# Extra TensorE matmuls added around the attention regions of the pipelined main loop

A Trainium2 kernel in raw Bass, reviewed for correctness before it was run.

## The reference

~~~python
import numpy as np
import jax
import jax.numpy as jnp
def _softmax(x, axis=-1):
    return jax.nn.softmax(x, axis=axis)
def _gelu(x):
    return jax.nn.gelu(x, approximate=True)
def _silu(x):
    return jax.nn.silu(x)
def _sigmoid(x):
    return jax.nn.sigmoid(x)
def _layernorm(x, axis=-1, eps=1e-05):
    m = jnp.mean(x, axis=axis, keepdims=True)
    v = jnp.var(x, axis=axis, keepdims=True)
    return (x - m) / jnp.sqrt(v + eps)
def _scatter_add(tgt, idx, src, axis=0):
    return tgt.at[idx].add(src)
def _segment_sum(src, seg, n):
    return jax.ops.segment_sum(src, seg, n)
kernel_name = 'mk_metaformer_d2_conv_nhwc256_r4_7118b2'
def setup_inputs(seed: int=0):
    np.random.seed(seed)
    _w = jnp.asarray
    def _rec_inputs():
        import jax
        import jax.numpy as jnp
        _gk = jax.random.key(seed)
        x = -0.0002023 + 1 * jax.random.normal(jax.random.fold_in(_gk, 1), (8, 56, 56, 64), jnp.float32)
        return x
    x = _rec_inputs()
    def _L0_conv_setup():
        import jax, jax.numpy as jnp
        import numpy as np
        NH, NWIN, TOPK = (8, 7, 4)
        key = jax.random.key(seed)
        ks = jax.random.split(key, 7)
        B, H, W, C = (8, 56, 56, 64)
        return {'x': jax.random.normal(ks[0], (B, H, W, C), jnp.float32), 'qkv_w': jax.random.normal(ks[1], (3 * C, C), jnp.float32) * C ** (-0.5), 'qkv_b': jax.random.normal(ks[2], (3 * C,), jnp.float32) * 0.02, 'lepe_w': jax.random.normal(ks[3], (C, 1, 3, 3), jnp.float32) * 0.1, 'lepe_b': jax.random.normal(ks[4], (C,), jnp.float32) * 0.02, 'out_w': jax.random.normal(ks[5], (C, C), jnp.float32) * C ** (-0.5), 'out_b': jax.random.normal(ks[6], (C,), jnp.float32) * 0.02}
    _L0_conv_all = _L0_conv_setup()
    _L0_conv_in = {k: v for k, v in _L0_conv_all.items() if k in ('qkv_w', 'qkv_b', 'lepe_w', 'lepe_b', 'out_w', 'out_b')}
    del _L0_conv_all
    def _L0_ffn_setup():
        import jax, jax.numpy as jnp
        import numpy as np
        NUM_EXPERTS = 8
        TOP_K = 2
        B, S, D = (8, 2048, 64)
        def _moe(tokens, router_w, w1, b1, w2, b2):
            N = tokens.shape[0]
            E = router_w.shape[0]
            logits = tokens.astype(jnp.float32) @ router_w.astype(jnp.float32).T
            probs = jax.nn.softmax(logits, axis=-1)
            rw, re = jax.lax.top_k(probs, TOP_K)
            if TOP_K > 1:
                rw = rw / jnp.maximum(rw.sum(-1, keepdims=True), 1e-12)
            rw = rw.astype(tokens.dtype)
            combine = jnp.zeros((N, E), tokens.dtype).at[jnp.arange(N)[:, None], re].set(rw)
            out = tokens
            for e in range(E):
                h = jax.nn.gelu(tokens @ w1[e] + b1[e], approximate=False)
                y = h @ w2[e] + b2[e]
                out = out + combine[:, e:e + 1] * y
            return out
        key = jax.random.key(seed)
        ks = jax.random.split(key, 4)
        scale = 1.0 / np.sqrt(D).astype(np.float32)
        return {'input_embeddings': jax.random.normal(ks[0], (B, S, D), jnp.float32), 'router_w': jax.random.normal(ks[1], (NUM_EXPERTS, D), jnp.float32) * scale, 'w1': jax.random.normal(ks[2], (NUM_EXPERTS, D, D), jnp.float32) * scale, 'b1': jnp.zeros((NUM_EXPERTS, D), jnp.float32), 'w2': jax.random.normal(ks[3], (NUM_EXPERTS, D, D), jnp.float32) * scale, 'b2': jnp.zeros((NUM_EXPERTS, D), jnp.float32)}
    _L0_ffn_all = _L0_ffn_setup()
    _L0_ffn_in = {k: v for k, v in _L0_ffn_all.items() if k in ('router_w', 'w1', 'b1', 'w2', 'b2')}
    del _L0_ffn_all
    def _L1_conv_setup():
        import jax, jax.numpy as jnp
        import numpy as np
        H_CONST = 1.0
        def binarize(w, H=H_CONST):
            return jnp.where(w >= 0, H, -H).astype(w.dtype)
        key = jax.random.key(seed)
        k1, k2 = jax.random.split(key)
        x = jax.random.normal(k1, (32, 56, 56, 64), dtype=jnp.float32)
        kernel = jax.random.normal(k2, (3, 3, 64, 64), dtype=jnp.float32) * 0.05
        return {'x': x, 'kernel': kernel}
    _L1_conv_all = _L1_conv_setup()
    _L1_conv_in = {k: v for k, v in _L1_conv_all.items() if k in ('kernel',)}
    del _L1_conv_all
    def _L1_ffn_setup():
        import jax, jax.numpy as jnp
        import numpy as np
        B, T, D, H, E = (16, 1024, 64, 128, 8)
        key = jax.random.key(seed)
        ks = jax.random.split(key, 5)
        x = jax.random.normal(ks[0], (B, T, D), dtype=jnp.float32)
        gate_w = jax.random.normal(ks[1], (D, E), dtype=jnp.float32) * 0.02
        gate_b = jnp.zeros((E,), dtype=jnp.float32)
        W1 = jax.random.normal(ks[2], (E, D, H), dtype=jnp.float32) * 0.02
        b1 = jnp.zeros((E, H), dtype=jnp.float32)
        W2 = jax.random.normal(ks[3], (E, H, D), dtype=jnp.float32) * 0.02
        b2 = jnp.zeros((E, D), dtype=jnp.float32)
        return {'x': x, 'gate_w': gate_w, 'gate_b': gate_b, 'W1': W1, 'b1': b1, 'W2': W2, 'b2': b2}
    _L1_ffn_all = _L1_ffn_setup()
    _L1_ffn_in = {k: v for k, v in _L1_ffn_all.items() if k in ('gate_w', 'gate_b', 'W1', 'b1', 'W2', 'b2')}
    del _L1_ffn_all
    return {'x': x, 'L0_conv_qkv_w': _L0_conv_in['qkv_w'], 'L0_conv_qkv_b': _L0_conv_in['qkv_b'], 'L0_conv_lepe_w': _L0_conv_in['lepe_w'], 'L0_conv_lepe_b': _L0_conv_in['lepe_b'], 'L0_conv_out_w': _L0_conv_in['out_w'], 'L0_conv_out_b': _L0_conv_in['out_b'], 'L0_ffn_router_w': _L0_ffn_in['router_w'], 'L0_ffn_w1': _L0_ffn_in['w1'], 'L0_ffn_b1': _L0_ffn_in['b1'], 'L0_ffn_w2': _L0_ffn_in['w2'], 'L0_ffn_b2': _L0_ffn_in['b2'], 'L1_conv_kernel': _L1_conv_in['kernel'], 'L1_ffn_gate_w': _L1_ffn_in['gate_w'], 'L1_ffn_gate_b': _L1_ffn_in['gate_b'], 'L1_ffn_W1': _L1_ffn_in['W1'], 'L1_ffn_b1': _L1_ffn_in['b1'], 'L1_ffn_W2': _L1_ffn_in['W2'], 'L1_ffn_b2': _L1_ffn_in['b2']}
def reference(x, L0_conv_qkv_w, L0_conv_qkv_b, L0_conv_lepe_w, L0_conv_lepe_b, L0_conv_out_w, L0_conv_out_b, L0_ffn_router_w, L0_ffn_w1, L0_ffn_b1, L0_ffn_w2, L0_ffn_b2, L1_conv_kernel, L1_ffn_gate_w, L1_ffn_gate_b, L1_ffn_W1, L1_ffn_b1, L1_ffn_W2, L1_ffn_b2):
    import jax
    import jax.numpy as jnp
    def _L0_conv_ref(x, qkv_w, qkv_b, lepe_w, lepe_b, out_w, out_b):
        import jax, jax.numpy as jnp
        import numpy as np
        NH, NWIN, TOPK = (8, 7, 4)
        B, H, W, C = x.shape
        nh, nwin, topk = (NH, NWIN, TOPK)
        hd = C // nh
        rh, rw = (H // nwin, W // nwin)
        nreg, S = (nwin * nwin, rh * rw)
        scale = C ** (-0.5)
        xc = jnp.transpose(x, (0, 3, 1, 2))
        qkv = jnp.einsum('bchw,oc->bohw', xc, qkv_w) + qkv_b[None, :, None, None]
        q, k, v = jnp.split(qkv, 3, axis=1)
        def pool(t):
            t = t.reshape(B, C, nwin, rh, nwin, rw)
            return t.mean(axis=(3, 5))
        q_r = jax.lax.stop_gradient(pool(q)).transpose(0, 2, 3, 1).reshape(B, nreg, C)
        k_r = jax.lax.stop_gradient(pool(k)).reshape(B, C, nreg)
        a_r = q_r @ k_r
        idx_r = jax.lax.top_k(a_r, topk)[1]
        def g2s(t):
            t = t.reshape(B, nh, hd, nwin, rh, nwin, rw)
            return jnp.einsum('bmdhpwq->bmhwpqd', t).reshape(B, nh, nreg, S, hd)
        qs, ks_, vs = (g2s(q), g2s(k), g2s(v))
        rg = jnp.broadcast_to(idx_r[:, None], (B, nh, nreg, topk))
        bI = jnp.arange(B)[:, None, None, None]
        hI = jnp.arange(nh)[None, :, None, None]
        key_g = ks_[bI, hI, rg]
        val_g = vs[bI, hI, rg]
        TS = topk * S
        attn = jnp.einsum('bhnsd,bhnkd->bhnsk', qs * scale, key_g.reshape(B, nh, nreg, TS, hd))
        k2 = TS // 8
        score, index = jax.lax.top_k(attn, k2)
        vflat = val_g.reshape(B, nh, nreg, TS, hd)
        bI2 = jnp.arange(B)[:, None, None, None, None]
        hI2 = jnp.arange(nh)[None, :, None, None, None]
        nI2 = jnp.arange(nreg)[None, None, :, None, None]
        v_sel = vflat[bI2, hI2, nI2, index]
        a_g = jax.nn.softmax(score, axis=-1)
        out = jnp.einsum('bhnsk,bhnskd->bhnsd', a_g, v_sel)
        out = out.reshape(B, nh, nwin, nwin, rh, rw, hd)
        out = jnp.einsum('bmhwpqd->bmdhpwq', out).reshape(B, C, H, W)
        lepe = jax.lax.conv_general_dilated(v, lepe_w, (1, 1), 'SAME', feature_group_count=C) + lepe_b[None, :, None, None]
        out = out + lepe
        out = jnp.einsum('bchw,oc->bohw', out, out_w) + out_b[None, :, None, None]
        return jnp.transpose(out, (0, 2, 3, 1))
    def _L0_ffn_ref(input_embeddings, router_w, w1, b1, w2, b2):
        import jax, jax.numpy as jnp
        import numpy as np
        NUM_EXPERTS = 8
        TOP_K = 2
        B, S, D = (8, 2048, 64)
        def _moe(tokens, router_w, w1, b1, w2, b2):
            N = tokens.shape[0]
            E = router_w.shape[0]
            logits = tokens.astype(jnp.float32) @ router_w.astype(jnp.float32).T
            probs = jax.nn.softmax(logits, axis=-1)
            rw, re = jax.lax.top_k(probs, TOP_K)
            if TOP_K > 1:
                rw = rw / jnp.maximum(rw.sum(-1, keepdims=True), 1e-12)
            rw = rw.astype(tokens.dtype)
            combine = jnp.zeros((N, E), tokens.dtype).at[jnp.arange(N)[:, None], re].set(rw)
            out = tokens
            for e in range(E):
                h = jax.nn.gelu(tokens @ w1[e] + b1[e], approximate=False)
                y = h @ w2[e] + b2[e]
                out = out + combine[:, e:e + 1] * y
            return out
        b, s, d = input_embeddings.shape
        tokens = input_embeddings.reshape(b * s, d)
        return _moe(tokens, router_w, w1, b1, w2, b2).reshape(b, s, d)
    def _L1_conv_ref(x, kernel):
        import jax, jax.numpy as jnp
        import numpy as np
        H_CONST = 1.0
        def binarize(w, H=H_CONST):
            return jnp.where(w >= 0, H, -H).astype(w.dtype)
        Wb = binarize(kernel)
        out = jax.lax.conv_general_dilated(x, Wb, window_strides=(1, 1), padding='SAME', dimension_numbers=('NHWC', 'HWIO', 'NHWC'))
        return out
    def _L1_ffn_ref(x, gate_w, gate_b, W1, b1, W2, b2):
        import jax, jax.numpy as jnp
        import numpy as np
        B, T, D, H, E = (16, 1024, 64, 128, 8)
        Bb, Tt, Dd = x.shape
        Ee = gate_w.shape[1]
        xf = x.reshape(-1, Dd)
        N = xf.shape[0]
        logits = xf @ gate_w + gate_b
        probs = jax.nn.softmax(logits, axis=-1)
        top2_vals, top2_idx = jax.lax.top_k(probs, 2)
        cw = jnp.zeros((N, Ee), dtype=xf.dtype).at[jnp.arange(N)[:, None], top2_idx].add(top2_vals)
        def step(acc, params):
            w1, bb1, w2, bb2, we = params
            h = jax.nn.gelu(xf @ w1 + bb1, approximate=False)
            y = h @ w2 + bb2
            return (acc + we[:, None] * y, None)
        out, _ = jax.lax.scan(step, jnp.zeros_like(xf), (W1, b1, W2, b2, cw.T))
        return out.reshape(Bb, Tt, Dd)
    def _gn(v, G=32, eps=1e-05):
        B_, H_, W_, C_ = v.shape
        g = v.reshape(B_, H_, W_, G, C_ // G)
        m = jnp.mean(g, axis=(1, 2, 4), keepdims=True)
        s = jnp.var(g, axis=(1, 2, 4), keepdims=True)
        return ((g - m) / jnp.sqrt(s + eps)).reshape(v.shape)
    def _ln_c(v, eps=1e-06):
        m = jnp.mean(v, axis=-1, keepdims=True)
        s = jnp.var(v, axis=-1, keepdims=True)
        return (v - m) / jnp.sqrt(s + eps)
    def _ln_t(v, eps=1e-05):
        m = jnp.mean(v, axis=-1, keepdims=True)
        s = jnp.var(v, axis=-1, keepdims=True)
        return (v - m) / jnp.sqrt(s + eps)
    def _to_tokens(v):
        B_, H_, W_, C_ = v.shape
        return v.reshape(B_, H_ * W_, C_)
    def _from_tokens(t, like):
        return t.reshape(like.shape)
    x = x + _L0_conv_ref(_ln_c(x), L0_conv_qkv_w, L0_conv_qkv_b, L0_conv_lepe_w, L0_conv_lepe_b, L0_conv_out_w, L0_conv_out_b)
    t = _to_tokens(x)
    t = t + _L0_ffn_ref(_ln_t(t), L0_ffn_router_w, L0_ffn_w1, L0_ffn_b1, L0_ffn_w2, L0_ffn_b2)
    x = _from_tokens(t, x)
    x = x + _L1_conv_ref(_ln_c(x), L1_conv_kernel)
    t = _to_tokens(x)
    t = t + _L1_ffn_ref(_ln_t(t), L1_ffn_gate_w, L1_ffn_gate_b, L1_ffn_W1, L1_ffn_b1, L1_ffn_W2, L1_ffn_b2)
    x = _from_tokens(t, x)
    return x
_drawn_inputs = setup_inputs
def setup_inputs(seed=0):
    import zlib
    import numpy as np
    out = dict(_drawn_inputs(seed))
    spreads = {'L0_ffn_b1': (0.0, 0.336),
     'L0_ffn_b2': (0.0, 0.1),
     'L1_ffn_gate_b': (0.0, 2.0),
     'L1_ffn_b1': (0.0, 2.0),
     'L1_ffn_b2': (0.0, 2.0)}
    factors = {'L1_ffn_gate_w': 8.0, 'L1_ffn_W1': 8.0, 'L1_ffn_W2': 8.0}
    for name, (base, spread) in spreads.items():
        noise = np.random.default_rng([zlib.crc32(name.encode()), seed]).standard_normal(out[name].shape)
        drawn = base * np.exp(spread * noise) if base else spread * noise
        out[name] = jnp.asarray(drawn.astype(out[name].dtype))
    for name, factor in factors.items():
        out[name] = (out[name] * factor).astype(out[name].dtype)
    return out
~~~

## The kernel before

This version passed the check below.

Parts that the change does not touch are left out, as marked.

~~~python
import concourse.bass as bass
from concourse import mybir
from contextlib import ExitStack
F32 = mybir.dt.float32
U32 = mybir.dt.uint32
BF16 = mybir.dt.bfloat16
ALU = mybir.AluOpType
ACT = mybir.ActivationFunctionType
AX = mybir.AxisListType
B, H, W, C = 8, 56, 56, 64
NWIN = 7
REG = NWIN * NWIN
RH = H // NWIN
RTOK = RH * RH
NHEAD, HD, TOPK = 8, 8, 4
NKEY = TOPK * RTOK
KSEL = NKEY // 8
HP = NHEAD // 2
STRIP = RH * W
NSTRIP = B * NWIN
TILE, NT = 112, 4
NE = 8
PW = W + 2
NREG = B * REG
SLOTS = 2 * NWIN
TURNS = NSTRIP // 2
RING = 7
AHEAD = 5
GONE = -3.0e38
VH = 2 * HD
HQ = 4
GATHER = 16 * (2 * TOPK + 1)
def program(nc, x, out, w):
    ctx = ExitStack()
    with ctx:
        def sb(name, shape, dt=F32):
            return ctx.enter_context(nc.sbuf_tensor(name, shape, dt))
        def pb(name):
            return ctx.enter_context(nc.psum_tensor(name, [128, 512], F32))
        ahead = []
        def sem(name, start=0):
            s = ctx.enter_context(nc.semaphore(name))
# ... lines 43 to 51 left out
        def dram(name, shape, dt=F32):
            return nc.dram_tensor(name, shape, dt).ap()
# ... lines 54 to 69 left out
        zpadb = sb("zpadb", [C, B, PW], BF16)
        ident_b = sb("ident_b", [128, 128], BF16)
        sel_b = [sb(f"sel_b{n}", [128, g, 128], BF16) for n, g in ((0, NE // 2), (1, NE))]
        b2_b = [sb(f"b2_b{n}", [128, 3, C], BF16) for n in (0, 1)]
        b2_d = [sb(f"b2_d{n}", [128, C]) for n in (0, 1)]
# ... lines 75 to 131 left out
        s_ps = [pb("s_ps0"), pb("s_ps1")]
        pT_ps, o_ps, a_ps = pb("pT_ps"), pb("o_ps"), pb("a_ps")
        y_ps, h_ps, g_ps = pb("y_ps"), pb("h_ps"), pb("g_ps")
        passed = {e.engine: ctx.enter_context(nc.semaphore(f"passed_{n}")) for n, e in
# ... lines 136 to 229 left out
                dve.wait_ge(a_norm, s + 1)
                alone(dve)
                stats(dve, a_x[i], a_st[i], a_mv[i], a_bn, 4 * s, a_stat)
            if step == 5:
                dve.wait_ge(a_ev, 5 * s + 12)
                dve.wait_ge(a_out[i], 96 * tau + 80)
                dve.tensor_reduce(out=a_sum[i][:, :], in_=a_qk[i][:], op=ALU.add, axis=AX.X).then_inc(a_pool, 1)
        def pool_a(pool, tau, i, step):
            s = tau * 2 + i
            if step == 1:
                pool.wait_ge(a_stat, s + 1)
                alone(pool)
                rstd(pool, a_mv[i], a_rs[i], 1e-6, a_tmp, s, a_rstd)
                pool.wait_ge(a_rstd, s + 1)
                pool.wait_ge(a_ev, 5 * s + 1)
                alone(pool)
                normalise(pool, a_x[i], a_mv[i], a_rs[i], a_xn[i], a_sub, s + 1, a_norm)
        def pe_a(pe, tau, i, step):
            s = tau * 2 + i
            if step == 3:
                pe.wait_ge(a_norm, s + 3)
                alone(pe)
                to_channels(pe, a_xn[i], a_ps).then_inc(a_full, 1)
                pe.wait_ge(a_ev, 5 * s + 11)
                alone(pe)
                pe.matmul(a_ps[:, 0:STRIP], k["wqkv"][:, 0:128], a_xT[i][:, :], start=True, stop=True).then_inc(a_full, 1)
                pe.wait_ge(a_ev, 5 * s + 13)
                alone(pe)
            if step == 4:
                for n in range(NWIN):
                    last = pe.matmul(a_ps[0:RTOK, n * C:(n + 1) * C], a_xT[i][:, n * RTOK:(n + 1) * RTOK],
                                     k["wqkv"][:, 128:192], start=True, stop=True)
                last.then_inc(a_full, 1)
                pe.wait_ge(a_ev, 5 * s + 14)
                alone(pe)
                pe.matmul(a_ps[0:C, 0:STRIP], k["wqkv"][:, 128:192],
                          a_xT[i][:, :].rearrange("c (w h q) -> c h w q", w=NWIN, h=RH),
                          start=True, stop=True).then_inc(a_full, 1)
                pe.wait_ge(a_ev, 5 * s + 15)
                alone(pe)
        def act_a(act, tau, i, step):
            s = tau * 2 + i
            if step == 3:
                act.wait_ge(a_full, 4 * s + 1)
                act.activation(a_xT[i][0:C, :].rearrange("c (w h q) -> c h w q", w=NWIN, h=RH),
                               a_ps[0:C, 0:STRIP].rearrange("c (h w q) -> c h w q", h=RH, w=NWIN), ACT.Copy).then_inc(a_ev, 1)
                act.wait_ge(a_out[i], 96 * tau + 80)
                act.wait_ge(a_full, 4 * s + 2)
                act.wait_ge(a_pool, s + 1)
                act.activation(a_qk[i][:].rearrange("c w t -> c (w t)"), a_ps[:, 0:STRIP], ACT.Copy).then_inc(a_ev, 1)
                for h in range(HQ):
                    last = act.activation(a_qe[i][:, :, h, :], a_ps[0:C, 0:STRIP].rearrange("c (w t) -> c w t", w=NWIN),
                                          ACT.Copy, scale=k["head"][0:C, h:h + 1])
                last.then_inc(a_ev, 1)
            if step == 4:
                act.wait_ge(a_full, 4 * s + 3)
                act.activation(a_v[i][:].rearrange("t w c -> t (w c)"), a_ps[0:RTOK, 0:STRIP], ACT.Copy).then_inc(a_ev, 1)
                act.wait_ge(a_full, 4 * s + 4)
                act.activation(a_vT[i][:, :, 1:W + 1], a_ps[0:C, 0:STRIP].rearrange("c (h w) -> c h w", h=RH),
                               ACT.Copy).then_inc(a_ev, 1)
        def sp_t(sp, tau, i, step, full):
            s = tau * 2 + i
            if step == 0:
                b, _ = split(sp, s, NWIN)
                for j in range(2):
                    strips = TURNS if full else tau + (4, 3 + i)[j]
                    sp.wait_ge(a_out[j], 96 * strips + 80)
                    alone(sp)
                sp.wait_ge(t_ev, s + 1)
                sp.dma_start(t_q[i][:], qr_d[bass.ds(s, 1)].rearrange("a c w -> (a c) w")).then_inc(t_in[i], 16)
                sp.dma_start(t_k[i][:], kr_d[bass.ds(b, 1)].rearrange("a c w -> (a c) w")).then_inc(t_in[i], 16)
        def pe_t(pe, tau, i, step):
            s = tau * 2 + i
            if step == 1:
                pe.wait_ge(t_in[i], 32 * (tau + 1))
                alone(pe)
                pe.matmul(a_ps[0:NWIN, 0:REG], t_q[i][:, :], t_k[i][:, :], start=True, stop=True).then_inc(t_full, 1)
                pe.wait_ge(t_ev, s + 3)
                alone(pe)
        def act_t(act, tau, i, step):
            s = tau * 2 + i
            if step == 1:
                act.wait_ge(t_full, s + 1)
                act.wait_ge(t_idx, s + 1)
                act.activation(t_a[i][:, :], a_ps[0:NWIN, 0:REG], ACT.Copy).then_inc(t_ev, 1)
        def dve_t(dve, tau, i, step):
            s = tau * 2 + i
            if step == 2:
                dve.wait_ge(t_ev, s + 3)
                alone(dve)
                dve.max(out=t_v[i][:, :], in_=t_a[i][:, :]).then_inc(t_max, 1)
                dve.wait_ge(t_used, s + 1)
                dve.wait_ge(t_max, s + 1)
                alone(dve)
                dve.max_index(out=t_i[i][:, :], in_max=t_v[i][:, :], in_values=t_a[i][:, :]).then_inc(t_idx, 1)
        def sp_gather(sp, tau, r):
            reg, slot = tau * SLOTS + r, r % RING
            b, _ = split(sp, reg, REG)
            got, win = b_in[slot], r % NWIN
            if win == 0:
                sp.wait_ge(t_idx, tau * 2 + r // NWIN + 3)
                alone(sp)
            sp.wait_ge(b_pv, reg + 1)
            alone(sp)
            _, best = nc.values_load_multi_w_load_instructions(t_i[(r // NWIN) % 2][win:win + 1, 0:TOPK], engines=[sp.engine],
                                                               min_val=0, max_val=REG - 1)
            for j in range(TOPK):
                src = sp.snap(best[j] + b * REG)
                half = (j % 2) * RTOK
                sp.dma_start(b_k[slot][:, j, :], k_d[bass.ds(src, 1)].rearrange("a c t -> (a c) t")).then_inc(got, 16)
                sp.dma_start(b_v[slot][half:half + RTOK, j // 2, :], v_d[bass.ds(src, 1)].rearrange("a t c -> (a t) c")).then_inc(got, 16)
            sp.dma_start(b_q[slot][:].rearrange("c h t -> c (h t)"),
                         q_d[bass.ds(reg, 1)].rearrange("a c h t -> (a c) (h t)")).then_inc(got, 16)
            if win == NWIN - 1:
                sp.sem_inc(t_used, 1)
        def pe_scores(pe, tau, r):
            reg = tau * SLOTS + r
            pe.wait_ge(b_in[r % RING], GATHER * (tau * 2 + r // RING + 1))
            pe.wait_ge(b_sc, reg + 1)
            alone(pe)
            for t in range(2):
                for g in range(2):
                    part = slice(32 * g, 32 * g + 32)
                    last = pe.matmul(s_ps[g][:, t * NKEY:(t + 1) * NKEY],
                                     b_q[r % RING][part, 2 * t:2 * t + 2, :].rearrange("c h t -> c (h t)"),
                                     b_k[r % RING][part, :, :].rearrange("c j t -> c (j t)"), start=True, stop=True)
            last.then_inc(b_qk, 1)
        def act_scores(act, tau, r):
            reg = tau * SLOTS + r
            act.wait_ge(b_exp, reg + 1)
            act.wait_ge(b_qk, reg + 3)
            for g in range(2):
                last = act.activation(b_s[r % 2][:, 2 * g:2 * g + 2, :].rearrange("p t n -> p (t n)"), s_ps[g][:, :], ACT.Copy)
            last.then_inc(b_sc, 1)
        def dve_select(dve, tau, r):
            reg, p = tau * SLOTS + r, r % 2
            chain = b_chain
            dve.wait_ge(b_sc, reg + 2)
            dve.wait_ge(b_prob, reg + 1)
            alone(dve)
            rounds = KSEL // 8
            for rnd in range(rounds):
                src = b_s[p] if rnd == 0 else b_r[p]
                for t in range(HP):
                    if rnd:
                        dve.wait_ge(chain, (2 * rnd - 1) * HP + t + 1)
                        alone(dve)
                    top = dve.max(out=b_v8[p][:, t, 8 * rnd:8 * rnd + 8], in_=src[:, t, :])
                    if (rnd, t) == (rounds - 1, HP - 1):
                        top.then_inc(b_top, 1)
                    else:
                        top.then_inc(chain, 1)
                for t in range(HP):
                    if (rnd, t) == (rounds - 1, HP - 1):
                        dve.wait_ge(b_top, reg + 1)
                        alone(dve)
                    else:
                        dve.wait_ge(chain, 2 * rnd * HP + t + 1)
                    last = dve.match_replace(out=b_r[p][:, t, :], in_to_replace=b_v8[p][:, t, 8 * rnd:8 * rnd + 8],
                                             in_values=src[:, t, :], imm_value=GONE)
                    if rnd < rounds - 1:
                        last.then_inc(chain, 1)
            last.then_inc(b_sel, 1)
            dve.sem_clear(chain)
        def act_sum(act, tau, r):
            reg, p = tau * SLOTS + r, r % 2
            act.wait_ge(b_prob, reg + 1)
            act.wait_ge(b_top, reg + 1)
            act.activation(b_nm[p][:, :], b_v8[p][:, :, 0], ACT.Copy, scale=-1.0).then_inc(b_neg, 1)
            act.wait_ge(b_neg, reg + 1)
            for t in range(HP):
                last = act.activation(b_x8[:, t, :], b_v8[p][:, t, :], ACT.Exp, bias=b_nm[p][:, t:t + 1],
                                      accum_out=b_den[p][:, t:t + 1])
            last.then_inc(b_sum, 1)
        def act_exp(act, tau, r):
            p = r % 2
            for t in range(HP):
                last = act.activation(b_e[p][:, t, :], b_s[p][:, t, :], ACT.Exp, bias=b_nm[p][:, t:t + 1])
            last.then_inc(b_exp, 1)
        def pool_inverse(pool, tau, r):
            reg, p = tau * SLOTS + r, r % 2
            pool.wait_ge(b_sum, reg + 1)
            alone(pool)
            pool.tensor_tensor(out=b_rec[p][:, :], in0=b_den[p][:, :], in1=k["mone"][:, 0:HP], op=ALU.pow).then_inc(b_inv, 1)
        def pool_mask(pool, tau, r):
            reg, p = tau * SLOTS + r, r % 2
            pool.wait_ge(b_inv, reg + 1)
            alone(pool)
            pool.wait_ge(b_sel, reg + 1)
            alone(pool)
            for t in range(HP):
                last = pool.tensor_scalar(out=b_r[p][:, t, :], in0=b_r[p][:, t, :], scalar1=GONE, scalar2=b_rec[p][:, t:t + 1],
                                          op0=ALU.is_le, op1=ALU.mult)
            last.then_inc(b_msk, 1)
        def pool_prob(pool, tau, r):
            reg, p = tau * SLOTS + r, r % 2
            pool.wait_ge(b_msk, reg + 1)
            pool.wait_ge(b_exp, reg + 3)
            pool.tensor_tensor(out=b_e[p][:, :, :], in0=b_e[p][:, :, :], in1=b_r[p][:, :, :],
                               op=ALU.mult).then_inc(b_prob, 1)
        def pe_turn(pe, tau, r, half):
            reg, p = tau * SLOTS + r, r % 2
            if half == 0:
                pe.wait_ge(b_prob, reg + 3)
                alone(pe)
            pe.wait_ge(b_ptc, 2 * reg + half + 1)
            alone(pe)
            for t in range(2 * half, 2 * half + 2):
                for c in range(2):
                    col = (t % 2) * 256 + c * 128
                    last = pe.transpose(pT_ps[:, col:col + 128], b_e[p][:, t, c * 128:(c + 1) * 128], k["ident"][:, :])
            last.then_inc(b_pt, 1)
        def act_turn(act, tau, r, half):
            reg = tau * SLOTS + r
            if half == 0:
                act.wait_ge(b_pv, reg + 7)
            act.wait_ge(b_pt, 2 * reg + half + 1)
            act.activation(b_pT[half][:, :], pT_ps[:, :], ACT.Copy).then_inc(b_ptc, 1)
        def pe_values(pe, tau, r):
            reg = tau * SLOTS + r
            pe.wait_ge(b_att, reg + 1)
            alone(pe)
            for half in range(2):
                pe.wait_ge(b_ptc, 2 * reg + half + 2)
                alone(pe)
                for c in range(2):
                    for t in (2 * half, 2 * half + 1):
                        col = (t % 2) * 256 + c * 128
                        last = pe.matmul(o_ps[32 * t:32 * t + VH, 0:128], b_v[r % RING][:, c, t * VH:(t + 1) * VH],
                                         b_pT[half][:, col:col + 128], start=(c == 0), stop=(c == 1))
            last.then_inc(b_pv, 1)
        def act_values(act, tau, r):
            reg, i, win = tau * SLOTS + r, (r // NWIN) % 2, r % NWIN
            act.wait_ge(b_pv, reg + 8)
            act.activation(b_at[i][:, :, :, win * RH:(win + 1) * RH],
                           o_ps[:, 0:128].rearrange("c (j h q) -> c j h q", j=2, h=RH), ACT.Copy).then_inc(b_att, 1)
        UP, DOWN, TURN, TURNED, GATE, GATED, LOW, LOWED = 10, 20, 30, 31, 32, 33, 34, 35
        groups = (NE // 2, NE)
        w1, w2, b1 = (k["w1_0"], k["w1_1"]), (k["w2_0"], k["w2_1"]), (k["b1_0"], k["b1_1"])
        gate = (k["gate_0"], k["gate_1"])
        LOADS = (16 * 6, 16 * 4)
        def sp_c(sp, tau, i, step, layer, last):
            S, D = cs[layer], cb_[layer]
# ... lines 473 to 506 left out
        def pe_c(pe, tau, i, step, layer, other):
            S, O, D, G = cs[layer], cs[1 - layer], cb_[layer], groups[layer]
# ... lines 509 to 543 left out
            if step == GATE:
                pe.wait_ge(S["xT"], s + 1)
                alone(pe)
                for t in range(NT):
                    last = pe.matmul(a_ps[0:TILE, t * NE:(t + 1) * NE], D["xT"][:, t * TILE:(t + 1) * TILE], gate[layer][:, :],
                                     start=True, stop=True)
                last.then_inc(S["lg"], 1)
            if step == GATED:
                pe.wait_ge(S["lc"], s + 1)
                alone(pe)
            if step == 4:
                pe.wait_ge(S["cw"], s + 1)
                alone(pe)
                for t in range(NT):
                    last = pe.matmul(h_ps[0:3 * NE, t * TILE:(t + 1) * TILE], D["cw3"][:, t, :, :].rearrange("p a e -> p (a e)"),
                                     ident_b[0:TILE, 0:TILE], start=True, stop=True)
                last.then_inc(S["ct"], 1)
            if UP <= step < UP + G:
# ... lines 562 to 568 left out
                alone(pe)
                pe.matmul(bank[:, 0:STRIP], w1[layer][:, g, :], D["xT"][:, :], start=True, stop=True).then_inc(S["h"], 1)
                pe.wait_ge(S["cb"], n + 1)
                alone(pe)
                pe.matmul(g_ps[:, 0:STRIP], sel_b[layer][:, g, :], D["cwT"][:, :], start=True, stop=True).then_inc(S["h"], 1)
            if DOWN <= step < DOWN + G:
                g = step - DOWN
                if g == 0:
# ... lines 577 to 581 left out
                    for t in range(NT):
                        for part in range(3):
                            pe.matmul(y_ps[0:TILE, t * C:(t + 1) * C], D["cwT"][:, t * TILE:(t + 1) * TILE], b2_b[layer][:, part, :],
                                      start=(t == 0 and part == 0), stop=False, skip_group_check=True)
                pe.wait_ge(S["hc"], s * G + g + 1)
                alone(pe)
                for t in range(NT):
                    last = pe.matmul(y_ps[0:TILE, t * C:(t + 1) * C], D["h"][g % 2][:, t * TILE:(t + 1) * TILE],
                                     w2[layer][:, g, :], start=False, stop=(g == G - 1), skip_group_check=True)
                last.then_inc(S["used"], 1)
            if step == 8 and layer == 0:
                pe.wait_ge(S["part"], s + 2)
                alone(pe)
                for t in range(NT):
                    last = pe.matmul(g_ps[:, t * TILE:(t + 1) * TILE], c_x3[:, t, 0:2, :].rearrange("p a c -> p (a c)"),
                                     ident_b[0:TILE, 0:TILE], start=True, stop=True)
                last.then_inc(S["pt"], 1)
            if step == LOW:
                pe.wait_ge(S["pT"], 2 * s + 3)
                alone(pe)
                for t in range(NT):
                    last = pe.matmul(g_ps[0:C, t * TILE:(t + 1) * TILE], c_x3[:, t, 2, :], ident_b[0:TILE, 0:TILE], start=True, stop=True)
                last.then_inc(S["pt2"], 1)
            if step == LOWED:
                pe.wait_ge(S["pT"], 2 * s + 4)
                alone(pe)
        def act_c(act, tau, i, step, layer):
            S, D, G = cs[layer], cb_[layer], groups[layer]
# ... lines 610 to 650 left out
        def pool_c(pool, tau, i, step, layer):
            S, D, G = cs[layer], cb_[layer], groups[layer]
# ... lines 653 to 684 left out
        def dve_c(dve, tau, i, step, layer):
            S, D, G = cs[layer], cb_[layer], groups[layer]
# ... lines 687 to 774 left out
        B_START = 5 * SLOTS
        PLACES = dict(
# ... lines 777 to 798 left out
        Y_LAG = (4, 3)
# ... lines 800 to 803 left out
        B_TURNS = (B_START // SLOTS, B_START // SLOTS + TURNS)
        MARKS = sorted({B_TURNS[0], B_TURNS[0] + 1, B_TURNS[1] - 1, B_TURNS[1]} |
# ... lines 806 to 822 left out
                    args = (2 * lo + c + NWIN - 1 >= NSTRIP,)
                if stage in ("c0", "c1"):
                    args = (int(stage[1]),)
                    if name == "sp":
                        args += (2 * lo + c + 2 > NSTRIP,)
                    if name == "pe":
                        o = c + (-Y_LAG[0], Y_LAG[1])[args[0]]
                        o_there = 0 <= 2 * lo + o < NSTRIP
                        args += ((n * 2 + o) if o_there else None,)
                fs[stage[0]](eng, tau, i, step, *args)
        names = list(w)
        with nc.Block() as block:
            @block.sync
            def _(sp):
                for name in names:
                    sp.dma_start(k[name][:], w[name]).then_inc(w_in, 16)
                sp.wait_ge(w_pool, 1)
                for row in (0, PW - 1):
                    sp.dma_start(vpad_d[:, :, row, :].rearrange("b c w -> c b w"), zpad[:]).then_inc(pad_out, 16)
                    for part in range(3):
                        sp.dma_start(cpad_d[:, part * C:(part + 1) * C, row, :].rearrange("b c w -> c b w"),
                                     zpadb[:]).then_inc(pad_out, 16)
                sp.wait_ge(pad_out, 8 * 16)
                for s, start in ahead:
                    sp.sem_inc(s, start)
            @block.gpsimd
            def _(pool):
                pool.memset(zpad[:], 0.0)
                pool.memset(zpadb[:], 0.0).then_inc(w_pool, 1)
                for i in range(2):
                    pool.memset(a_vT[i][:], 0.0)
                pool.memset(c_hmp[:], 0.0)
                pool.memset(c_lop[:], 0.0)
            @block.vector
            def _(dve):
                xTs = a_xT + [cb_[0]["xT"], cb_[1]["xT"]]
                dve.memset(o_ps[:, :], 0.0)
                for d in cb_:
                    dve.memset(d["cwT"][:, :], 0.0)
                for xT in xTs:
                    last = dve.memset(xT[C:128, :], 0.0)
                last.then_inc(w_dve, 1)
                dve.wait_ge(w_dve, 1)
                for xT in xTs:
                    dve.memset(xT[C:C + 1, :], 1.0)
                dve.wait_ge(w_in, 16 * len(names))
                alone(dve)
                up, low = slice(0, C), slice(C, 128)
                for n, (half, tap) in enumerate([(up, dx) for dx in range(3)] + [(low, 3 + dx) for dx in range(3)] +
                                                [(up, 6), (low, 7), (up, 8)]):
                    dve.tensor_scalar(out=lepe_tap[half, (0, 1, 2, 0, 1, 2, 3, 3, 4)[n], :], in0=k["outT"][half, :],
                                      scalar1=k["lepe"][half, tap:tap + 1], scalar2=None, op0=ALU.mult)
                dve.tensor_copy(ident_b[:, :], k["ident"][:, :])
                steps = 1
                def link(ins):
                    nonlocal steps
                    steps += 1
                    ins.then_inc(w_dve, 1)
                    dve.wait_ge(w_dve, steps)
                link(dve.tensor_scalar(out=k["conv"][:, :, :], in0=k["conv"][:, :, :], scalar1=0.0, scalar2=None, op0=ALU.is_ge))
                link(dve.tensor_scalar(out=conv_tap[:, :, :], in0=k["conv"][:, :, :], scalar1=2.0, scalar2=-1.0, op0=ALU.mult, op1=ALU.add))
                dve.tensor_copy(conv_low[up, 0:3, :], conv_tap[up, 0:3, :])
                dve.tensor_copy(conv_low[low, 0:3, :], conv_tap[low, 3:6, :])
                dve.tensor_copy(conv_low[up, 3:6, :], conv_tap[up, 6:9, :])
                for n in (0, 1):
                    b2 = k[f"b2_{n}"]
                    dve.tensor_copy(sel_b[n][:, :, :], k[f"sel_{n}"][:, :, :])
                    link(dve.tensor_copy(b2_b[n][:, 0, :], b2[:, :]))
                    link(dve.tensor_tensor(out=b2_d[n][:, :], in0=b2[:, :], in1=b2_b[n][:, 0, :], op=ALU.subtract))
                    link(dve.tensor_copy(b2_b[n][:, 1, :], b2_d[n][:, :]))
                    link(dve.tensor_tensor(out=b2_b[n][:, 2, :], in0=b2_d[n][:, :], in1=b2_b[n][:, 1, :], op=ALU.subtract))
                dve.wait_ge(w_pe, 1)
                dve.tensor_tensor(out=out_bias[:, :], in0=a_ps[0:C, 0:1], in1=k["outb"][:, :], op=ALU.add)
            @block.tensor
            def _(pe):
                pe.wait_ge(w_in, 16 * len(names))
                alone(pe)
                pe.matmul(a_ps[0:C, 0:1], k["outT"][0:C, :], k["lepeb"][:, :], start=True, stop=True).then_inc(w_pe, 1)
        with nc.Block() as block:
            @block.sync
            def _(sp):
                def turn(n, lo):
                    b, first, last = n - B_TURNS[0], lo == B_TURNS[0], lo == B_TURNS[1] - 1
                    on = B_TURNS[0] <= lo < B_TURNS[1]
                    if first:
                        for r in range(AHEAD):
                            sp_gather(sp, b, r)
                    for r in range(SLOTS):
                        if on:
                            if r + AHEAD < SLOTS or not last:
                                sp_gather(sp, b, r + AHEAD)
                        steps(sp, "sp", n, lo, r, dict(a=sp_a, t=sp_t, c=sp_c), 0, 1)
                run(sp, turn)
                sp.wait_ge(cs[1]["out"], 16 * NSTRIP + 16)
                alone(sp)
                sp.wait_ge(cs[0]["out"], 16 * NSTRIP + 16)
                alone(sp)
                sp.wait_ge(cs[0]["pout"], 32 * NSTRIP + 32)
                alone(sp)
            @block.tensor
            def _(pe):
                fs = dict(a=pe_a, t=pe_t, c=pe_c)
                def turn(n, lo):
                    b, first, last = n - B_TURNS[0], lo == B_TURNS[0], lo == B_TURNS[1] - 1
                    on = B_TURNS[0] <= lo < B_TURNS[1]
                    if first:
                        pe_scores(pe, b, 0)
                        pe_scores(pe, b, 1)
                    for r in range(SLOTS):
                        before = on and (r >= 1 or not first)
                        steps(pe, "pe", n, lo, r, fs, 0, 0.2)
                        if before:
                            pe_turn(pe, b, r - 1, 0)
                        if on and (r + 2 < SLOTS or not last):
                            pe_scores(pe, b, r + 2)
                        if before:
                            pe_turn(pe, b, r - 1, 1)
                        steps(pe, "pe", n, lo, r, fs, 0.2, 0.4)
                        steps(pe, "pe", n, lo, r, fs, 0.4, 0.6)
                        if before:
                            pe_values(pe, b, r - 1)
                        steps(pe, "pe", n, lo, r, fs, 0.6, 1)
                    if last:
                        pe_turn(pe, b, SLOTS - 1, 0)
                        pe_turn(pe, b, SLOTS - 1, 1)
                        pe_values(pe, b, SLOTS - 1)
                run(pe, turn)
            @block.scalar
            def _(act):
                fs = dict(a=act_a, t=act_t, c=act_c)
                def turn(n, lo):
                    b, first, last = n - B_TURNS[0], lo == B_TURNS[0], lo == B_TURNS[1] - 1
                    on = B_TURNS[0] <= lo < B_TURNS[1]
                    if first:
                        act_scores(act, b, 0)
                        act_scores(act, b, 1)
                    for r in range(SLOTS):
                        before = on and (r >= 1 or not first)
                        if on:
                            act_sum(act, b, r)
                            act_exp(act, b, r)
                        steps(act, "act", n, lo, r, fs, 0, 0.2)
                        if before:
                            act_turn(act, b, r - 1, 0)
                        if on and (r + 2 < SLOTS or not last):
                            act_scores(act, b, r + 2)
                        if before:
                            act_turn(act, b, r - 1, 1)
                        steps(act, "act", n, lo, r, fs, 0.2, 0.4)
                        steps(act, "act", n, lo, r, fs, 0.4, 0.6)
                        if before:
                            act_values(act, b, r - 1)
                        steps(act, "act", n, lo, r, fs, 0.6, 1)
                    if last:
                        act_turn(act, b, SLOTS - 1, 0)
                        act_turn(act, b, SLOTS - 1, 1)
                        act_values(act, b, SLOTS - 1)
                run(act, turn)
            @block.vector
            def _(dve):
                def turn(n, lo):
                    b, first, last = n - B_TURNS[0], lo == B_TURNS[0], lo == B_TURNS[1] - 1
                    on = B_TURNS[0] <= lo < B_TURNS[1]
                    for r in range(SLOTS):
                        if on:
                            dve_select(dve, b, r)
                        steps(dve, "dve", n, lo, r, dict(a=dve_a, t=dve_t, c=dve_c), 0, 1)
                run(dve, turn)
            @block.gpsimd
            def _(pool):
                fs = dict(a=pool_a, c=pool_c)
                def turn(n, lo):
                    b, first, last = n - B_TURNS[0], lo == B_TURNS[0], lo == B_TURNS[1] - 1
                    on = B_TURNS[0] <= lo < B_TURNS[1]
                    for r in range(SLOTS):
                        if on:
                            pool_inverse(pool, b, r)
                            pool_mask(pool, b, r)
                        steps(pool, "pool", n, lo, r, fs, 0.2, 0.3)
                        steps(pool, "pool", n, lo, r, fs, 0.3, 0.5)
                        if on:
                            pool_prob(pool, b, r)
                        steps(pool, "pool", n, lo, r, fs, 0.5, 1)
                run(pool, turn)
def kernel(**inputs):
    import numpy as np
    import concourse.bacc as bacc
    from concourse.bass_utils import run_bass_kernel_spmd as run
    a = {n: np.asarray(v) for n, v in inputs.items()}
    f = np.float32
    lay = {}
    def full(v):
        return np.concatenate([v, np.zeros((128 - len(v),) + v.shape[1:], f)])
    lay["wqkv"] = full(np.concatenate([a["L0_conv_qkv_w"].T, a["L0_conv_qkv_b"][None, :]]))
    lay["outT"] = np.tile(a["L0_conv_out_w"].T, (2, 1))
    att = np.zeros((HP, 32, 2, C), f)
    for half in range(2):
        att[:, half * HD:(half + 1) * HD, half] = a["L0_conv_out_w"].T.reshape(HP, 2, HD, C)[:, half]
    lay["att"] = att.reshape(128, 2, C)
    lay["outb"] = a["L0_conv_out_b"].reshape(C, 1)
    lay["lepe"] = np.tile(a["L0_conv_lepe_w"].reshape(C, 9), (2, 1))
    lay["lepeb"] = a["L0_conv_lepe_b"].reshape(C, 1)
    lay["conv"] = np.tile(a["L1_conv_kernel"].reshape(9, C, C).transpose(1, 0, 2), (2, 1, 1))
    lay["gate_0"] = full(np.concatenate([a["L0_ffn_router_w"].T, np.zeros((1, NE), f)]))
    lay["gate_1"] = full(np.concatenate([a["L1_ffn_gate_w"], a["L1_ffn_gate_b"][None, :]]))
    lay["w1_0"] = full(a["L0_ffn_w1"].reshape(4, 2, C, C).transpose(2, 0, 1, 3).reshape(C, 4, 128))
    lay["b1_0"] = a["L0_ffn_b1"].reshape(4, 128).T
    lay["w2_0"] = a["L0_ffn_w2"].reshape(4, 128, C).transpose(1, 0, 2)
    lay["b2_0"] = full(np.tile(a["L0_ffn_b2"], (3, 1)))
    lay["w1_1"] = full(a["L1_ffn_W1"].transpose(1, 0, 2))
    lay["b1_1"] = a["L1_ffn_b1"].T
    lay["w2_1"] = a["L1_ffn_W2"].transpose(1, 0, 2)
    lay["b2_1"] = full(np.tile(a["L1_ffn_b2"], (3, 1)))
    rows = np.arange(128)
    lay["ident"] = np.eye(128, dtype=f)
    lay["head"] = ((rows // HD % HQ)[:, None] == np.arange(HQ)[None, :]).astype(f) * f(C ** -0.5)
    expert = np.arange(NE)
    expert3 = np.arange(3 * NE) % NE
    lay["sel_0"] = full((expert3[:, None, None] == 2 * np.arange(4)[None, :, None] + (rows // C)[None, None, :]).astype(f))
    lay["sel_1"] = full(np.broadcast_to((expert3[:, None, None] == expert[None, :, None]), (3 * NE, NE, 128)).astype(f))
    lay["iota"] = np.broadcast_to(expert.astype(f), (128, NE))
    lay["mhalf"] = np.full((128, NT), -0.5, f)
    lay["mone"] = np.full((128, NT), -1.0, f)
    nc = bacc.Bacc("TRN2", target_bir_lowering=False, num_devices=1)
    arrays = {"in_x": np.ascontiguousarray(a["x"])}
    x = nc.dram_tensor("in_x", a["x"].shape, F32, kind="ExternalInput").ap()
    w = {}
    for name, v in lay.items():
        v = np.ascontiguousarray(v)
        arrays["in_" + name] = v
        w[name] = nc.dram_tensor("in_" + name, v.shape, F32, kind="ExternalInput").ap()
    out = nc.dram_tensor("out_0", (B, H, W, C), F32, kind="ExternalOutput").ap()
    program(nc, x, out, w)
    r = run(nc, [arrays], core_ids=[0])
    return r.results[0]["out_0"]
~~~

## The change

The change aims to keep the matmul array busy while the pipelined turns wait on other engines, so that its clock stays at the full rate. A helper, `pe_keep`, issues dense bf16 matmuls from constants already in SBUF, 256 columns each. Their results go to columns 256 to 511 of `o_ps`, which no other code reads. Eight are issued after the score matmuls and eight at the end of each region's slot, whenever the attention stage is on.

~~~diff
--- before.py
+++ after.py
@@ -341,8 +341,11 @@
             sp.dma_start(b_q[slot][:].rearrange("c h t -> c (h t)"),
                          q_d[bass.ds(reg, 1)].rearrange("a c h t -> (a c) (h t)")).then_inc(got, 16)
             if win == NWIN - 1:
                 sp.sem_inc(t_used, 1)
+        def pe_keep(pe, n):
+            for _ in range(n):
+                pe.matmul(o_ps[:, 256:512], ident_b[:, :], sel_b[1][:, 0:2, :].rearrange("p e c -> p (e c)"), start=True, stop=True)
         def pe_scores(pe, tau, r):
             reg = tau * SLOTS + r
             pe.wait_ge(b_in[r % RING], GATHER * (tau * 2 + r // RING + 1))
             pe.wait_ge(b_sc, reg + 1)
@@ -934,15 +937,19 @@
                         if before:
                             pe_turn(pe, b, r - 1, 0)
                         if on and (r + 2 < SLOTS or not last):
                             pe_scores(pe, b, r + 2)
+                        if on:
+                            pe_keep(pe, 8)
                         if before:
                             pe_turn(pe, b, r - 1, 1)
                         steps(pe, "pe", n, lo, r, fs, 0.2, 0.4)
                         steps(pe, "pe", n, lo, r, fs, 0.4, 0.6)
                         if before:
                             pe_values(pe, b, r - 1)
                         steps(pe, "pe", n, lo, r, fs, 0.6, 1)
+                        if on:
+                            pe_keep(pe, 8)
                     if last:
                         pe_turn(pe, b, SLOTS - 1, 0)
                         pe_turn(pe, b, SLOTS - 1, 1)
                         pe_values(pe, b, SLOTS - 1)
~~~

## The check

The check is the build for the chip, then a run in the instruction-level simulator with its race detector on. The run must end, and the outputs must be finite and agree with the reference within bounds. The ways it can end:

A. it passes
B. a data race: two accesses to the same memory (SBUF, PSUM or DRAM) that nothing orders, a PSUM bank conflict among them
C. a semaphore race: a wait that different increments can meet, or an increment or clear that is not ordered with a wait and can change what the wait sees
D. deadlock or hang: instructions wait on each other for ever, whether the build finds the cycle, the simulator stops, or the run times out
E. NaN or inf turns up in an output or on the way
F. wrong values: finite, but they differ from the reference by more than the check allows
G. a read of memory that was never written or still holds another tile's data, or an access out of bounds
H. the build refuses the kernel: no space, an operand or instruction that the hardware rules do not allow, or a check of the builder such as low-precision accumulation
I. the chip stops the program with an error

## The review, before the run

**PSUM bank of `o_ps` (highest risk).** `pb` gives each tensor `[128, 512]` F32, which is 2 KiB per partition and exactly one bank. The kernel holds `s_ps` twice, then `pT_ps`, `o_ps`, `a_ps`, `y_ps`, `h_ps` and `g_ps`. All eight banks are therefore taken, and the filler has to share one.

ScalarE reads this bank in `act_values` through `o_ps[:, 0:128]`. The new matmuls write `o_ps[:, 256:512]` on all 128 partitions. The bytes are disjoint, but the bank and all four quadrants are the same. The Trainium skill's page "PSUM — Partial Sum Buffer" counts a TensorE write against a ScalarE read in one bank and quadrant as a collision even at disjoint columns.

The existing order runs both ways. `act_values` waits for `b_pv >= reg + 8`, and `pe_values` waits for `b_att >= reg + 1` before it writes the bank again. `pe_keep` contains no wait at all.

**Trace of the end-of-slot call, first attention turn, r = 1.**
- `pe_values(0)` raises `b_pv` from 7 to 8, and ScalarE starts its copy of 128 columns.
- TensorE runs whatever `steps(..., 0.6, 1)` holds, then issues eight 256-column matmuls at once.
- The copy takes about 0.3 µs. The fillers last about 0.9 µs warm or 1.7 µs cold, so real overlap is likely.
- The next wait on `b_att` is in `pe_values(1)`, in the following slot.

**Trace of the mid-slot call, r = 2.** The open question is whether an intermediate wait implies that `act_values(0)` has finished.
- `pe_turn(1, 0)` waits for `b_prob >= 4`, which needs `act_exp(1)`. ScalarE issues that at the head of slot 1, before `act_values(0)`.
- The same call waits for `b_ptc >= 3`, which is `act_turn(0, 1)`, also before `act_values(0)`.
- `pe_scores(4)` waits for `b_sc >= 5`, which is `act_scores(3)`, issued in slot 1 before `act_values(0)`.
- None of these orders the read before the write.

Waits inside `steps`, such as `a_ev` or `S["hc"]`, could order a particular slot if they need a ScalarE instruction issued after `act_values`. The placement table is not shown. There are 14 slots in each of 28 turns, and the convolution and FFN stages probably do not all run in the early turns. It is not credible that every slot holds such a wait.

**Accumulation bits.** `start=True` clears the bits of the whole bank, but no accumulation in `o_ps` is open across a call. `pe_values` opens with `start=(c == 0)` and closes with `stop=(c == 1)` in one uninterrupted sequence on the same engine. This is safe.

**Values.** Columns 0 to 127 are not written by the fillers, and nothing reads columns 256 to 511. The zeros memset into the unused rows of each quadrant stay in place. The outputs should be unaffected in value.

**Operands.** `ident_b` is `[128, 128]` bf16. `sel_b[1][:, 0:2, :]` flattens to 256 bf16 columns and is contiguous. The output is 256 fp32 columns inside one bank. Both sources are fully written in the setup block, before the main block starts. Safe.

**Semaphores and progress.** The helper neither waits nor increments, so no count changes and no new cycle can arise. TensorE only reaches later waits slightly later.

**Earlier writer.** VectorE's `dve.memset(o_ps[:, :], 0.0)` is in the setup block, ahead of the main block. Safe.

**Least trusted place.** The `pe_keep(pe, 8)` at the end of the slot, directly after `pe_values` has released ScalarE onto the same bank. A wait on `b_att` before each group would close it, at the price of some of the idle time the change hoped to fill. The remaining chance of a pass rests on a detector that compares only bytes.

Chances: A 14, B 79, C 1, D 1, E 1, F 1, G 1, H 1, I 1.
Forecast: B

## The result

The version failed with a data race.

~~~text
PsumBankConflict: PSUM bank conflict (core 0): Activation READ(o_ps) and the earlier PE WRITE(o_ps) both use PSUM bank 3, partitions 0-31, and nothing orders them: the earlier instruction is PE instruction #233 and engine Activation is only synchronized with PE instructions through #225. Two engines may not access one 2048-byte PSUM bank within the same 32-partition quadrant at the same time, reads included and whether or not their bytes overlap (here partitions 0-127 on PE and 0-127 on Activation): the bank is one single-ported RAM per partition and the hardware does not arbitrate. On trn2 the NEFF runs to completion and NRT reports TRAINIUM_NC_ERROR_TYPE_PSUM_COLLISION (NRT_EXEC_COMPLETED_WITH_ERR, code 1004), a colliding read can return corrupted data and a colliding Activation or DVE write is mostly dropped; measured for every pairing of a PE write, an Activation read or write and a DVE read or write in one block, clean across quadrants and across banks. Order the two with a semaphore wait, or put them on different banks. (neuron-cc's scheduler fences such pairs, in a pass concourse does not run; Tile serializes the accesses to each PSUM bank.)
Prior Instruction I-10007 :  PE Matmult out=[dt.float32@o_ps_set+256:[[512, 128], [1, 256]]] in=[dt.bfloat16@sel_b1_set:[[1024, 128], [1, 256]], dt.bfloat16@ident_b_set:[[128, 128], [1, 128]]] start_tensor_calc=True stop_tensor_calc=True tile_size=(128, 128) tile_position=(0, 0) 
Current Instruction I-21141 : ACT Activation wait:S[b_pv]>=9 out=[dt.float32@b_at0_set+8:[[896, 128], [56, 16], [1, 8]]] in=[dt.float32@o_ps_set:[[512, 128], [1, 128]], 0, 1, 0] func=ActivationFunctionType.Copy  update:S[b_att]++1
~~~

## The repair

A later version passed the same check. Against the failing version:

~~~diff
--- before.py
+++ after.py
@@ -336,21 +336,18 @@
             for j in range(TOPK):
                 src = sp.snap(best[j] + b * REG)
                 half = (j % 2) * RTOK
                 sp.dma_start(b_k[slot][:, j, :], k_d[bass.ds(src, 1)].rearrange("a c t -> (a c) t")).then_inc(got, 16)
                 sp.dma_start(b_v[slot][half:half + RTOK, j // 2, :], v_d[bass.ds(src, 1)].rearrange("a t c -> (a t) c")).then_inc(got, 16)
             sp.dma_start(b_q[slot][:].rearrange("c h t -> c (h t)"),
                          q_d[bass.ds(reg, 1)].rearrange("a c h t -> (a c) (h t)")).then_inc(got, 16)
             if win == NWIN - 1:
                 sp.sem_inc(t_used, 1)
-        def pe_keep(pe, n):
-            for _ in range(n):
-                pe.matmul(o_ps[:, 256:512], ident_b[:, :], sel_b[1][:, 0:2, :].rearrange("p e c -> p (e c)"), start=True, stop=True)
         def pe_scores(pe, tau, r):
             reg = tau * SLOTS + r
             pe.wait_ge(b_in[r % RING], GATHER * (tau * 2 + r // RING + 1))
             pe.wait_ge(b_sc, reg + 1)
             alone(pe)
             for t in range(2):
                 for g in range(2):
                     part = slice(32 * g, 32 * g + 32)
                     last = pe.matmul(s_ps[g][:, t * NKEY:(t + 1) * NKEY],
@@ -424,25 +421,34 @@
                 last = pool.tensor_scalar(out=b_r[p][:, t, :], in0=b_r[p][:, t, :], scalar1=GONE, scalar2=b_rec[p][:, t:t + 1],
                                           op0=ALU.is_le, op1=ALU.mult)
             last.then_inc(b_msk, 1)
         def pool_prob(pool, tau, r):
             reg, p = tau * SLOTS + r, r % 2
             pool.wait_ge(b_msk, reg + 1)
             pool.wait_ge(b_exp, reg + 3)
             pool.tensor_tensor(out=b_e[p][:, :, :], in0=b_e[p][:, :, :], in1=b_r[p][:, :, :],
                                op=ALU.mult).then_inc(b_prob, 1)
+        def pe_keep(pe, ps, n):
+            for _ in range(n):
+                pe.matmul(ps[:, 0:256], ident_b[:, :], sel_b[1][:, 0:2, :].rearrange("p e c -> p (e c)"), start=True, stop=True)
         def pe_turn(pe, tau, r, half):
             reg, p = tau * SLOTS + r, r % 2
+            if half == 1:
+                pe.wait_ge(b_att, reg + 1)
+                alone(pe)
+                pe_keep(pe, o_ps, 8)
+            pe.wait_ge(b_ptc, 2 * reg + half + 1)
+            alone(pe)
+            if half == 0:
+                pe_keep(pe, pT_ps, 8)
             if half == 0:
                 pe.wait_ge(b_prob, reg + 3)
                 alone(pe)
-            pe.wait_ge(b_ptc, 2 * reg + half + 1)
-            alone(pe)
             for t in range(2 * half, 2 * half + 2):
                 for c in range(2):
                     col = (t % 2) * 256 + c * 128
                     last = pe.transpose(pT_ps[:, col:col + 128], b_e[p][:, t, c * 128:(c + 1) * 128], k["ident"][:, :])
             last.then_inc(b_pt, 1)
         def act_turn(act, tau, r, half):
             reg = tau * SLOTS + r
             if half == 0:
                 act.wait_ge(b_pv, reg + 7)
@@ -932,29 +938,25 @@
                         pe_scores(pe, b, 0)
                         pe_scores(pe, b, 1)
                     for r in range(SLOTS):
                         before = on and (r >= 1 or not first)
                         steps(pe, "pe", n, lo, r, fs, 0, 0.2)
                         if before:
                             pe_turn(pe, b, r - 1, 0)
                         if on and (r + 2 < SLOTS or not last):
                             pe_scores(pe, b, r + 2)
-                        if on:
-                            pe_keep(pe, 8)
                         if before:
                             pe_turn(pe, b, r - 1, 1)
                         steps(pe, "pe", n, lo, r, fs, 0.2, 0.4)
                         steps(pe, "pe", n, lo, r, fs, 0.4, 0.6)
                         if before:
                             pe_values(pe, b, r - 1)
                         steps(pe, "pe", n, lo, r, fs, 0.6, 1)
-                        if on:
-                            pe_keep(pe, 8)
                     if last:
                         pe_turn(pe, b, SLOTS - 1, 0)
                         pe_turn(pe, b, SLOTS - 1, 1)
                         pe_values(pe, b, SLOTS - 1)
                 run(pe, turn)
             @block.scalar
             def _(act):
                 fs = dict(a=act_a, t=act_t, c=act_c)
                 def turn(n, lo):
~~~

## Which parts matter

Each of these was run through the same check:

- only the part of the repair at lines 438 to 439 (from `pe.wait_ge(b_ptc, 2 * reg + half + 1)`) of the failing version: failed with a data race ("PsumBankConflict: PSUM bank conflict (core 0): Activation READ(pT_ps) and the earlier PE WRITE(pT_ps) both use PSUM bank 2, partitions 0-31, and nothing orders them: the earlier instruction is PE instruction #172 and engine Activation is only synchronized with PE instructions through #157. Two engines may not access one 2048-byte PSUM bank within the same 32-partition quadrant at the same time, reads included and whether or not their bytes overlap (here partitions 0-127 on PE and 0-127 on Activation): the bank is one single-ported RAM per partition and t")
- only the part of the repair at lines 941 to 942 (from `if on:`) of the failing version: failed with a data race, as before
- only the part of the repair at lines 950 to 951 (from `if on:`) of the failing version: failed with a data race ("PsumBankConflict: PSUM bank conflict (core 0): PE WRITE(o_ps) and the earlier Activation READ(o_ps) both use PSUM bank 3, partitions 0-31, and nothing orders them: the earlier instruction is Activation instruction #125 and engine PE is only synchronized with Activation instructions through #124. Two engines may not access one 2048-byte PSUM bank within the same 32-partition quadrant at the same time, reads included and whether or not their bytes overlap (here partitions 0-127 on Activation and 0-127 on PE): the bank is one single-ported RAM per partition")
- the repair without its part at lines 345 to 347 (from `def pe_keep(pe, n):`) of the failing version: passed the check
- the repair without its part at lines 433 to 435 (from `def pe_turn(pe, tau, r, half):`) of the failing version: failed with a data race ("PsumBankConflict: PSUM bank conflict (core 0): Activation READ(pT_ps) and the earlier PE WRITE(pT_ps) both use PSUM bank 2, partitions 0-31, and nothing orders them: the earlier instruction is PE instruction #149 and engine Activation is only synchronized with PE instructions through #141. Two engines may not access one 2048-byte PSUM bank within the same 32-partition quadrant at the same time, reads included and whether or not their bytes overlap (here partitions 0-127 on PE and 0-127 on Activation): the bank is one single-ported RAM per partition and t")
- the repair without its part at lines 438 to 439 (from `pe.wait_ge(b_ptc, 2 * reg + half + 1)`) of the failing version: passed the check

## Why

**The fault.** `pe_keep` writes `o_ps[:, 256:512]` on all 128 partitions and contains no wait. `pb` makes `o_ps` one full bank of 512 fp32 columns, the bank from which `act_values` reads `o_ps[:, 0:128]`. The bytes are disjoint, but bank and quadrants are shared, so every filler must be ordered with every such read.

The reported read waits for `S[b_pv]>=9` and writes `b_at0` at offset 8. `act_values` waits for `reg + 8`, so `reg` is 1. Offset 8 is `win * RH` with `win` 1, which agrees.

In the first attention turn, TensorE issues `pe_values(pe, b, r - 1)` for region 1 in slot `r` = 2, and its last matmul raises `b_pv` to 9. That releases ScalarE. TensorE then runs `steps(..., 0.6, 1)` and the end-of-slot `pe_keep(pe, 8)`.

The tool says ScalarE is synchronized with TensorE through #225 and the conflicting write is #233. The gap of eight is the size of one filler group. That fits the eight matmuls right after `pe_values`, with nothing between that the tool counts. The placement of the steps is left out, so this is a fit, not a proof.

**Both call sites are at fault.** With only the mid-slot call removed (lines 941 to 942), the check fails as before. With only the end-of-slot call removed (950 to 951), it fails in the other direction: a PE write of `o_ps` after an Activation read, with PE synchronized through #124 and the read at #125. The mid-slot group of a slot comes after the `pe_values` that released the previous slot's `act_values`, and in the code shown the next wait on `b_att` is in `pe_values`, further down.

**What removes it.** Both calls go, and the fillers move behind waits inside `pe_turn`.

- For `half == 1`, the group on `o_ps` follows `pe.wait_ge(b_att, reg + 1)`, the wait that already guards `pe_values(reg)`. It means that `act_values` of the previous region has finished reading. The next reader, `act_values(reg)`, waits for a `b_pv` increment that TensorE issues after the fillers.
- For `half == 0`, the group goes to `pT_ps` after `pe.wait_ge(b_ptc, 2 * reg + half + 1)`, so the previous `act_turn` has read that bank. The four transposes then overwrite all 512 columns before `b_pt` rises.

This is a cure: each access is ordered by a semaphore on both sides. The moved group now writes columns 0 to 255 of `o_ps`, including rows 16 to 31 of each quadrant, which used to hold zeros. Those rows receive finite 0/1 values, and `lay["att"]` has zeros in them. The check passed.

**What has nothing to do with it.** Deleting the old `def pe_keep(pe, n)` (345 to 347) is tidying: without it the repair passes, since the later definition of the same name replaces the earlier. Deleting the old `b_ptc` wait (438 to 439) is not needed either: the repair passes with both waits present.

Two part runs show a different race. Deleting 438 to 439 alone, or leaving out the insertion at 433 to 435, leaves `pe_turn` with no wait on `b_ptc`. The transposes then race with `act_turn` on `pT_ps`, bank 2. Those runs show that the moved wait is needed, and say nothing about `o_ps`.

**Smallest repair.** Deleting the two calls leaves the version before plus an unused helper. The version before passed; that exact text was not run.

**Not settled.** The runs do not say why region 1's read was reported rather than region 0's, which has the same shape one slot earlier. Waits in the omitted steps may order that pair.

## On a chip

Yes, wherever the two accesses overlap in time: the Trainium skill's page "PSUM — Partial Sum Buffer" reports that a TensorE write against a ScalarE read in one bank and quadrant ends with status 1004 and mostly corrupted reads, disjoint columns included. Here the corrupted read would go into `b_at`, the attention output. Overlap is likely because, as far as the tool's instruction numbers show, the fillers directly follow the matmul that releases the read, but no run on a chip is shown.

## The review in hindsight

The review was right in letter and cause. The deciding step was to count the banks: eight `[128, 512]` tensors fill all eight, so the filler must share one. It then noted that `o_ps[:, 256:512]` and `o_ps[:, 0:128]` lie in the same bank and quadrants, and that "`pe_keep` contains no wait at all". It treated disjoint columns as no protection.

The place it trusted least, the end-of-slot call after `pe_values`, fits the reported pair. Its second trace, that the waits on `b_prob`, `b_ptc` and `b_sc` all stop short of `act_values`, agrees with the run with only the end-of-slot call removed, which fails with a PE write after an Activation read; the message does not name the slot.

One detail differs. It traced the end-of-slot race for `r` = 1, against region 0's read, while the report names region 1's read, in slot 2. The review had said that waits inside `steps` could order a particular slot, so this is not an error of reasoning.

Its suggested wait on `b_att` before each group is what the repair does for one of the two groups. The repair moved the other group to `pT_ps`, behind `b_ptc`.

## What to carry to other kernels

When a change adds matmuls whose result nobody reads, treat their output as a real write to the whole PSUM bank and every quadrant it touches. Unused columns of a live bank are not free space: find every read and write of that bank in those quadrants by another engine, and a wait or a draining barrier that orders it with the new write, in both directions where the two alternate. Check each call site separately, because here either one alone was enough to fail. A place to try for a filler is after the wait that already guards the bank's next real write and before the increment that releases its next reader; then check that no accumulation group is open in the bank there, and what later reads the values the filler leaves.
